# Graph-attention layer with residual layer norm: buffer count of the query-window pool in the two-group step pipeline

A Trainium2 kernel in Tile, reviewed for correctness before it was run.

## The reference

~~~python
import numpy as np
import jax
import jax.numpy as jnp
def _softmax(x, axis=-1):
    return jax.nn.softmax(x, axis=axis)
def _gelu(x):
    return jax.nn.gelu(x, approximate=True)
def _silu(x):
    return jax.nn.silu(x)
def _sigmoid(x):
    return jax.nn.sigmoid(x)
def _layernorm(x, axis=-1, eps=1e-05):
    m = jnp.mean(x, axis=axis, keepdims=True)
    v = jnp.var(x, axis=axis, keepdims=True)
    return (x - m) / jnp.sqrt(v + eps)
def _scatter_add(tgt, idx, src, axis=0):
    return tgt.at[idx].add(src)
def _segment_sum(src, seg, n):
    return jax.ops.segment_sum(src, seg, n)
kernel_name = 'mk_gnn_resnorm_d1_gnn_r8_220b8f'
def setup_inputs(seed: int=0):
    np.random.seed(seed)
    _w = jnp.asarray
    def _rec_inputs():
        import jax
        import jax.numpy as jnp
        _gk = jax.random.key(seed)
        x = -0.0005121 + 1.001 * jax.random.normal(jax.random.fold_in(_gk, 1), (6250, 64), jnp.float32)
        _s = jax.random.randint(jax.random.fold_in(_gk, 2), (100000,), 0, 6250, jnp.int32)
        _d = jax.random.randint(jax.random.fold_in(_gk, 3), (100000,), 0, 6250, jnp.int32)
        _loop = jnp.arange(6250, dtype=jnp.int32)
        src = jnp.concatenate([_s, _d, _loop])
        dst = jnp.concatenate([_d, _s, _loop])
        _o = jnp.argsort(dst, stable=True)
        src = src[_o]
        dst = dst[_o]
        edge_attr_64 = -8.16379e-05 + 0.999858 * jax.random.normal(jax.random.fold_in(_gk, 11), (206250, 64), jnp.float32)
        return (x, src, dst, edge_attr_64)
    x, src, dst, edge_attr_64 = _rec_inputs()
    def _L0_gnn_setup():
        import jax, jax.numpy as jnp
        import numpy as np
        N = 6250
        EG = 200000
        IN = 64
        OUT = 64
        H = 4
        D = OUT // H
        key = jax.random.key(seed)
        ks = jax.random.split(key, 12)
        s = 1.0 / np.sqrt(IN)
        return {'x': jax.random.normal(ks[0], (N, IN), jnp.float32), 'edge_attr': jax.random.normal(ks[1], (EG, IN), jnp.float32), 'edge_index': jax.random.randint(ks[2], (2, EG), 0, N, jnp.int32), 'Wq': jax.random.uniform(ks[3], (OUT, IN), jnp.float32, -s, s), 'bq': jax.random.uniform(ks[4], (OUT,), jnp.float32, -s, s), 'Wk': jax.random.uniform(ks[5], (OUT, IN), jnp.float32, -s, s), 'bk': jax.random.uniform(ks[6], (OUT,), jnp.float32, -s, s), 'We': jax.random.uniform(ks[7], (OUT, IN), jnp.float32, -s, s), 'be': jax.random.uniform(ks[8], (OUT,), jnp.float32, -s, s), 'Wv': jax.random.uniform(ks[9], (OUT, IN), jnp.float32, -s, s), 'bv': jax.random.uniform(ks[10], (OUT,), jnp.float32, -s, s)}
    _L0_gnn_all = _L0_gnn_setup()
    _L0_gnn_in = {k: v for k, v in _L0_gnn_all.items() if k in ('Wq', 'bq', 'Wk', 'bk', 'We', 'be', 'Wv', 'bv')}
    del _L0_gnn_all
    return {'x': x, 'src': src, 'dst': dst, 'edge_attr_64': edge_attr_64, 'L0_gnn_Wq': _L0_gnn_in['Wq'], 'L0_gnn_bq': _L0_gnn_in['bq'], 'L0_gnn_Wk': _L0_gnn_in['Wk'], 'L0_gnn_bk': _L0_gnn_in['bk'], 'L0_gnn_We': _L0_gnn_in['We'], 'L0_gnn_be': _L0_gnn_in['be'], 'L0_gnn_Wv': _L0_gnn_in['Wv'], 'L0_gnn_bv': _L0_gnn_in['bv']}
def reference(x, src, dst, edge_attr_64, L0_gnn_Wq, L0_gnn_bq, L0_gnn_Wk, L0_gnn_bk, L0_gnn_We, L0_gnn_be, L0_gnn_Wv, L0_gnn_bv):
    import jax
    import jax.numpy as jnp
    def _L0_gnn_ref(x, edge_attr, edge_index, Wq, bq, Wk, bk, We, be, Wv, bv):
        import jax, jax.numpy as jnp
        import numpy as np
        N = 6250
        EG = 200000
        IN = 64
        OUT = 64
        H = 4
        D = OUT // H
        n = x.shape[0]
        Qh = (x @ Wq.T + bq).reshape(n, H, D)
        Kh = (x @ Wk.T + bk).reshape(n, H, D)
        Vh = (x @ Wv.T + bv).reshape(n, H, D)
        Ee = (edge_attr @ We.T + be).reshape(-1, H, D)
        src = edge_index[0]
        dst = edge_index[1]
        score = (Kh[src] * Qh[dst] * (1.0 / np.sqrt(D)) * Ee).sum(-1)
        score = jnp.exp(jnp.clip(score, -5.0, 5.0))
        msg = Vh[src] * score[..., None]
        wV = jax.ops.segment_sum(msg, dst, num_segments=n)
        return wV.reshape(n, H * D)
    edge_index = jnp.stack([src, dst])
    x = _layernorm(x + _L0_gnn_ref(x, edge_attr_64, edge_index, L0_gnn_Wq, L0_gnn_bq, L0_gnn_Wk, L0_gnn_bk, L0_gnn_We, L0_gnn_be, L0_gnn_Wv, L0_gnn_bv), axis=-1)
    return x
_drawn_inputs = setup_inputs
def setup_inputs(seed=0):
    import zlib
    import numpy as np
    out = dict(_drawn_inputs(seed))
    spreads = {}
    factors = {'L0_gnn_bq': 2.919}
    for name, (base, spread) in spreads.items():
        noise = np.random.default_rng([zlib.crc32(name.encode()), seed]).standard_normal(out[name].shape)
        drawn = base * np.exp(spread * noise) if base else spread * noise
        out[name] = jnp.asarray(drawn.astype(out[name].dtype))
    for name, factor in factors.items():
        out[name] = (out[name] * factor).astype(out[name].dtype)
    return out
~~~

## The kernel before

This version deadlocked:

~~~text
DeadlockException: Deadlock detected!
Tile qw_1271 (needed by I-1272, InstDMACopy from kernel.py::127) is waiting for a slot of tag 'qw' (without tag= or offset=, a tile's tag is its name) of pool 'windows' (bufs=6); all of that tag's slots are held by qw_1147, qw_1149, qw_666, qw_668, qw_670, qw_672.
Tile pq_1412 (needed by I-1413, InstMatmult from kernel.py::401) is waiting for a slot of tag 'pq' (without tag= or offset=, a tile's tag is its name) of pool 'psum' (bufs=1); all of that tag's slots are held by pq_1275.
If the tiles on a line above must be live at the same time, raise bufs= for their tag or give some of them another tag.
  line 717, in kernel: with tile.TileContext(nc) as tc:
~~~

~~~python
from contextlib import ExitStack
import concourse.bass as bass
import concourse.tile as tile
from concourse import mybir
from concourse._compat import with_exitstack
F32 = mybir.dt.float32
BF16 = mybir.dt.bfloat16
I32 = mybir.dt.int32
AF = mybir.ActivationFunctionType
OP = mybir.AluOpType
AX = mybir.AxisListType
P = 128
N = 6250
C = 64
H = 4
D = C // H
E = 206250
T = -(-E // P)
G = 8
NG = -(-T // G)
STEPS = [(g, 2) for g in range(0, NG - 8, 2)] + [(g, 1) for g in range(NG - 8, NG)]
NS = len(STEPS)
NR2 = 112
LG = 2
RG = 16
NB = 50
NR = P * NB
RING = 8
STEP = 31
SLACK = 27
BATCHES = 16, 32, 47
KEYS = 26 * 8
W = 42
CB = 10
KVB = 5
XG = 4
TB = 4
T0 = 3
M0 = 16
MA = 16
AHEAD = 3
PAD = N
SPARE = N + 1
TABLES = 4
BIG = N // P
REST = N - BIG * P
def tiles_of(g):
    return min(G, T - g * G)
def tiles_in(s):
    return sum(tiles_of(g) for g in groups_of(s))
def groups_of(s):
    return range(STEPS[s][0], STEPS[s][0] + STEPS[s][1])
PICKED = [s + AHEAD for s in range(M0, NS, 2) if s + AHEAD < NS and STEPS[s + AHEAD][1] == 2]
def about_where(g):
    return STEP * g + g // 32
def layer_norm(nc, pool, acc, p, b):
    mean = pool.tile([P, b], F32, name="mean")[:p]
    nc.vector.tensor_reduce(mean, acc, axis=AX.X, op=OP.add)
    nc.vector.tensor_scalar(mean, mean, 1.0 / C, None, op0=OP.mult)
    nc.vector.tensor_sub(acc, acc, mean[:, :, None].to_broadcast([p, b, C]))
    sq = pool.tile([P, b, C], F32, name="sq")[:p]
    nc.scalar.activation(sq, acc, AF.Square)
    var = pool.tile([P, b], F32, name="var")[:p]
    nc.vector.tensor_reduce(var, sq, axis=AX.X, op=OP.add)
    nc.vector.tensor_scalar(var, var, 1.0 / C, 1e-5, op0=OP.mult, op1=OP.add)
    nc.scalar.activation(var, var, AF.Sqrt)
    nc.vector.reciprocal(var, var)
    nc.vector.tensor_mul(acc, acc, var[:, :, None].to_broadcast([p, b, C]))
@with_exitstack
def tile_gnn(ctx: ExitStack, tc: tile.TileContext, x, xT, wT, bias, beT, weT, eT, src, dst, dst_rows,
             out):
    nc = tc.nc
    consts = ctx.enter_context(tc.tile_pool(name="consts", bufs=1))
    dram = ctx.enter_context(tc.tile_pool(name="dram", bufs=1, space=bass.MemoryType.DRAM))
    ctx.enter_context(tc.manual_schedule())
    kv_tab = dram.tile([NR, 2 * C], F32, name="kv_tab")
    q3_tab = dram.tile([NR, 3 * C], BF16, name="q3_tab")
    kv_v = kv_tab.rearrange("(p b) c -> p b c", p=P)
    q3_v = q3_tab.rearrange("(p b) (i c) -> p b i c", p=P, i=3)
    src_i = consts.tile([P, T], I32, name="src_i")
    dst_i = consts.tile([P, T], I32, name="dst_i")
    kvs = [consts.tile([P, 2 * G, 2 * C], F32, name=f"kv{i}") for i in range(KVB)]
    def kv_of(g):
        s = max(s for s in range(NS) if STEPS[s][0] <= g)
        j = (g - STEPS[s][0]) * G
        return kvs[s % KVB][:, j:j + G, :]
    diff = consts.tile([P, P], I32, name="diff")
    nc.gpsimd.iota(diff, pattern=[[1, P]], base=0, channel_multiplier=-1)
    col_i = consts.tile([P, P], I32, name="col_i")
    nc.gpsimd.iota(col_i, pattern=[[1, P]], base=0, channel_multiplier=0)
    row_i = consts.tile([P, 1], I32, name="row_i")
    nc.gpsimd.iota(row_i, pattern=[[0, 1]], base=0, channel_multiplier=1)
    ident = consts.tile([P, P], F32, name="ident")
    ident_b = consts.tile([P, P], BF16, name="ident_b")
    row = consts.tile([P, 1], F32, name="row")
    row3 = consts.tile([P, 1], F32, name="row3")
    ones_b = consts.tile([3, P], BF16, name="ones_b")
    key = consts.tile([P, T], BF16, name="key")
    node_i = consts.tile([P, NB], I32, name="node_i")
    key_i = consts.tile([P, KEYS], I32, name="key_i")
    base = consts.tile([2, NR2], I32, name="base")
    above = consts.tile([P, 7, 32], F32, name="above")
    below = consts.tile([P, 7, 32], F32, name="below")
    key_rows = consts.tile([NR2, 2, G * P], BF16, name="key_rows")
    n_wide = consts.tile([1, 1], I32, name="n_wide")
    we_sb = consts.tile([P, 2 * C], F32, name="we_sb")
    be_p = consts.tile([3, G, C], BF16, name="be_p")
    acc = consts.tile([P, RING, 4, C], F32, name="acc")
    loads = ctx.enter_context(tc.tile_pool(name="loads", bufs=4))
    windows = ctx.enter_context(tc.tile_pool(name="windows", bufs=6))
    ET, QW, at = {}, {}, {}
    def fetch_edges(q):
        lo, hi = q * LG * G // 2, min((q + 1) * LG * G, T) // 2
        et = loads.tile([P, LG * G // 2, P], F32, name="et")
        nc.sync.dma_start(et[:, :hi - lo, :], eT[:, lo:hi, :])
        for g in range(q * LG, min((q + 1) * LG, NG)):
            ET[g] = et[:, (g % LG) * G // 2:(g % LG + 1) * G // 2, :]
    def fetch_queries(g):
        if g % RG == 0:
            for i in range(2):
                _, vs = nc.values_load_multi_w_load_instructions(
                    base[i:i + 1, g // 2:(g + RG) // 2], engines=[mybir.EngineType.SP], min_val=0,
                    max_val=N, skip_runtime_bounds_check_because="the least of some destinations")
                for k, v in enumerate(vs):
                    at[g + 2 * k + i] = v
        QW[g] = windows.tile([3 * W, C], BF16, name="qw")
        nc.sync.dma_start(QW[g], q3_tab[bass.ds(at[g], W), :].rearrange("n (i c) -> (n i) c", i=3))
    with tc.tile_pool(name="nodes", bufs=1) as nodes, \
            tc.tile_pool(name="chunks", bufs=3) as chunks, \
            tc.tile_pool(name="npsum", bufs=4, space=bass.MemoryType.PSUM) as npsum:
        nc.vector.memset(acc, 0.0)
        about_i = nodes.tile([NG // 2, 2], I32, name="about_i")
        nc.gpsimd.iota(about_i, pattern=[[STEP, 2]], base=0, channel_multiplier=2 * STEP)
        from_i = nodes.tile([P, 7, 32], I32, name="from_i")
        nc.gpsimd.iota(from_i, pattern=[[32 * STEP + 1, 7], [STEP, 32]], base=P - SLACK,
                       channel_multiplier=0)
        nc.gpsimd.iota(node_i, pattern=[[1, NB]], base=0, channel_multiplier=NB)
        over_i = nodes.tile([P, 6], I32, name="over_i")
        nc.gpsimd.iota(over_i, pattern=[[-16, 6]], base=-16, channel_multiplier=1)
        three_i = nodes.tile([P, W], I32, name="three_i")
        nc.gpsimd.iota(three_i, pattern=[[-3, W]], base=-3, channel_multiplier=1)
        src_x = nodes.tile([P, XG * G], I32, name="src_x")
        nc.scalar.dma_start(src_x, src[:, :XG * G])
        w_sb = nodes.tile([C + 1, 3 * C], F32, name="w_sb")
        nc.sync.dma_start(w_sb[:C, :], wT)
        nc.sync.dma_start(w_sb[C:C + 1, :], bias)
        xT_sb = nodes.tile([C + 1, NR], F32, name="xT_sb")
        rows_i = nodes.tile([NR2, 2, G * P], I32, name="rows_i")
        for i in range(NB // CB):
            s = slice(i * CB * P, (i + 1) * CB * P)
            (nc.scalar, nc.sync)[i % 2].dma_start(xT_sb[:C, s], xT[:, s])
            nc.vector.memset(xT_sb[C:C + 1, s], 1.0)
            if i == 0:
                nc.vector.tensor_scalar(w_sb[:, :C], w_sb[:, :C], 1.0 / D ** 0.5, None, op0=OP.mult)
        wkv = nodes.tile([P, 2, 2 * C], F32, name="wkv")
        nc.vector.memset(wkv, 0.0)
        for i in range(2):
            nc.sync.dma_start(wkv[i * C:(i + 1) * C, i, :], wT[:, :2 * C])
        bkv = nodes.tile([3, 2 * C], F32, name="bkv")
        nc.sync.dma_start(bkv, bias[:, :2 * C].to_broadcast([3, 2 * C]))
        be_sb = nodes.tile([3, C], F32, name="be_sb")
        nc.sync.dma_start(be_sb, beT.to_broadcast([3, C]))
        nc.vector.memset(we_sb, 0.0)
        nc.sync.dma_start(we_sb[:C, :C], weT)
        nc.sync.dma_start(we_sb[C:, C:], weT)
        XS = [nodes.tile([P, G, C], F32, name=f"xs{g}") for g in range(XG)]
        for g in range(XG):
            for j in range(G):
                nc.gpsimd.indirect_dma_start(
                    out=XS[g][:, j, :], out_offset=None, in_=x[:, :],
                    in_offset=bass.IndirectOffsetOnAxis(ap=src_x[:, g * G + j:g * G + j + 1], axis=0))
        nc.vector.tensor_scalar(ident, diff, 0.0, None, op0=OP.is_equal)
        nc.vector.tensor_copy(ident_b, ident)
        nc.vector.tensor_copy(row, row_i)
        about = nodes.tile([NG // 2, 2], F32, name="about")
        nc.vector.tensor_copy(about, about_i)
        over = nodes.tile([P, 6], F32, name="over")
        nc.vector.tensor_scalar(over, over_i, -0.5, None, op0=OP.is_gt)
        more32 = nodes.tile([P, 1], F32, name="more32")
        nc.vector.tensor_reduce(more32, over, axis=AX.X, op=OP.add)
        nc.vector.tensor_scalar(about, about, more32[:NG // 2], None, op0=OP.add)
        three = nodes.tile([P, W], F32, name="three")
        nc.vector.tensor_scalar(three, three_i, -0.5, None, op0=OP.is_gt)
        nc.vector.tensor_reduce(row3, three, axis=AX.X, op=OP.add)
        nc.vector.tensor_scalar(row3, row3, 3.0, None, op0=OP.mult)
        nc.vector.memset(ones_b, 1.0)
        bkv_p = nodes.tile([3, G // 2, 2 * C], BF16, name="bkv_p")
        def three_parts(out_, values, n, times):
            part = nodes.tile([3, n], BF16, name="part", bufs=2)
            mask = nodes.tile([3, 1], F32, name="mask", bufs=2)
            cut = nodes.tile([3, n], F32, name="cut", bufs=2)
            nc.vector.memset(cut, 0.0)
            for i in range(3):
                nc.vector.tensor_copy(part, values)
                nc.vector.tensor_scalar(mask, row[:3], float(i), None, op0=OP.is_equal)
                nc.vector.scalar_tensor_tensor(cut, part, mask, cut, op0=OP.mult, op1=OP.add)
                if i < 2:
                    nc.vector.tensor_sub(values, values, part)
            nc.vector.tensor_copy(out_, cut[:, None, :].to_broadcast([3, times, n]))
        def weights():
            nc.vector.tensor_scalar(wkv[:, :, :C], wkv[:, :, :C], 1.0 / D ** 0.5, None, op0=OP.mult)
            nc.vector.tensor_scalar(bkv[:, :C], bkv[:, :C], 1.0 / D ** 0.5, None, op0=OP.mult)
            three_parts(bkv_p, bkv, 2 * C, G // 2)
        most = nodes.tile([NR2, 2], F32, name="most")
        least = nodes.tile([NR2, 2], F32, name="least")
        def destinations():
            turned = npsum.tile([2, NR2], F32, name="ps")
            nc.tensor.transpose(turned, least, ident[:NR2, :NR2])
            nc.vector.tensor_copy(base, turned)
            nc.vector.tensor_sub(most, most, least)
            nc.vector.tensor_scalar(most, most, W - 0.5, None, op0=OP.is_gt)
            off = nodes.tile([NG // 2, 2], F32, name="off")
            nc.vector.tensor_sub(about, least[:NG // 2], about)
            nc.vector.tensor_scalar(off, about, SLACK + 0.5, None, op0=OP.is_gt)
            nc.vector.tensor_add(most[:NG // 2], most[:NG // 2], off)
            nc.vector.tensor_scalar(off, about, -SLACK - 0.5, None, op0=OP.is_lt)
            nc.vector.tensor_add(most[:NG // 2], most[:NG // 2], off)
            wide = nodes.tile([NR2, 1], F32, name="wide")
            nc.vector.tensor_reduce(wide, most, axis=AX.X, op=OP.add)
            one = nodes.tile([NR2, 1], F32, name="one")
            nc.vector.memset(one, 1.0)
            for i in range(2):
                nc.vector.tensor_scalar(key_rows[:, i], rows_i[:, i], least[:, i:i + 1], 3.0,
                                        op0=OP.subtract, op1=OP.mult)
            return wide, one
        def masks():
            nc.vector.tensor_scalar(from_i, from_i, P - 1, None, op0=OP.bitwise_and)
            from_f = nodes.tile([P, 7, 32], F32, name="from_f")
            nc.vector.tensor_copy(from_f, from_i)
            nc.vector.tensor_scalar(above, from_f, row, None, op0=OP.is_le)
            nc.vector.tensor_scalar(below, from_f, row, None, op0=OP.is_gt)
        q3 = nodes.tile([P, NB, 3, C], BF16, name="q3")
        for i in range(NB // CB):
            bs = slice(i * CB, (i + 1) * CB)
            kv_sb = chunks.tile([P, CB, 2 * C], F32, name="kv_sb")
            for b in range(0, CB, 2):
                ps = npsum.tile([P, 2, 2 * C], F32, name="ps")
                for u in range(2):
                    c0 = (i * CB + b + u) * P
                    nc.tensor.matmul(ps[:, u, :], xT_sb[:, c0:c0 + P], w_sb[:, :2 * C], start=True,
                                     stop=True)
                nc.scalar.activation(kv_sb[:, b:b + 2, :], ps, AF.Copy)
            nc.sync.dma_start(kv_v[:, bs, :], kv_sb)
            if i == 0:
                nc.sync.dma_start(rows_i, dst_rows)
        nc.sync.dma_start(src_i, src)
        nc.sync.dma_start(dst_i, dst)
        for b in range(RING):
            nc.sync.dma_start(acc[:, b, 3, :], x[b * P:(b + 1) * P, :])
        for q in range(2):
            fetch_edges(q)
        weights()
        nc.vector.tensor_reduce(most, rows_i, axis=AX.X, op=OP.max)
        nc.vector.tensor_reduce(least, rows_i, axis=AX.X, op=OP.min)
        wide, one = destinations()
        late = []
        def rest_of_q():
            q, two = late.pop(0)
            nc.scalar.activation(q3[:, two, 1], q, AF.Copy)
            nc.vector.tensor_sub(q3[:, two, 2], q, q3[:, two, 1])
        for i in range(NB // CB):
            for b in range(0, CB, 2):
                two = slice(i * CB + b, i * CB + b + 2)
                ps = npsum.tile([P, 2, 2 * C], F32, name="ps")
                q = ps[:, :, :C]
                for u in range(2):
                    c0 = (i * CB + b + u) * P
                    nc.tensor.matmul(q[:, u, :], xT_sb[:, c0:c0 + P], w_sb[:, 2 * C:], start=True,
                                     stop=True)
                nc.scalar.activation(q3[:, two, 0], q, AF.Copy)
                nc.vector.tensor_sub(q, q, q3[:, two, 0])
                late.append((q, two))
                if len(late) > 1:
                    rest_of_q()
            if late and b == CB - 2:
                rest_of_q()
            bs = slice(i * CB, (i + 1) * CB)
            nc.sync.dma_start(q3_v[:, bs], q3[:, bs])
        three_parts(be_p, be_sb, C, G)
        masks()
        pw = npsum.tile([1, 1], F32, name="ps")
        nc.tensor.matmul(pw, wide, one, start=True, stop=True)
        nc.vector.tensor_copy(n_wide, pw)
        for g in range(4):
            fetch_queries(g)
        for g in range(XG):
            for h in range(2):
                tp = npsum.tile([P, 2, P], F32, name="tp", bufs=2)
                for u in range(2):
                    j = 4 * h + 2 * u
                    nc.tensor.transpose(tp[:, u, :],
                                        XS[g][:, j:j + 2, :].rearrange("p j c -> p (j c)"), ident)
                xe = nodes.tile([P, 2, P], F32, name="xe", bufs=2)
                nc.scalar.activation(xe, tp, AF.Copy)
                pv = npsum.tile([P, 4, 2 * C], F32, name="pv", bufs=2)
                nc.tensor.matmul(pv, ones_b, bkv_p, start=True, stop=False, skip_group_check=True)
                for u in range(2):
                    nc.tensor.matmul(pv[:, 2 * u:2 * u + 2, :], xe[:, u, :], wkv, start=False,
                                     stop=u == 1, skip_group_check=True)
                nc.scalar.activation(kv_of(g)[:, 4 * h:4 * h + 4, :], pv, AF.Copy)
    def edge_values(pe, et, n):
        nc.tensor.matmul(pe[:, :n, :], ones_b, be_p[:, :n, :], start=True, stop=False,
                         skip_group_check=True)
        for u in range(n // 2):
            nc.tensor.matmul(pe[:, 2 * u:2 * u + 2, :], et[:, u, :], we_sb, start=False,
                             stop=u == n // 2 - 1, skip_group_check=True)
    def keys(t0):
        n = min(KEYS, T - t0)
        nc.vector.tensor_scalar(key_i[:, :n], dst_i[:, t0:t0 + n], P - 1, None, op0=OP.bitwise_and)
        nc.vector.tensor_copy(key[:, t0:t0 + n], key_i[:, :n])
    def gather_kv(g, j):
        t = g * G + j
        nc.gpsimd.indirect_dma_start(
            out=kv_of(g)[:, j, :], out_offset=None, in_=kv_tab[:, :],
            in_offset=bass.IndirectOffsetOnAxis(ap=src_i[:, t:t + 1], axis=0))
    for g in range(XG, 2 * KVB - 2):
        for j in range(G):
            gather_kv(g, j)
    rv = nc.values_load(n_wide[0:1, 0:1], min_val=0, max_val=NR2 * 4)
    with tc.If(rv == 0) as branch:
        with tc.tile_pool(name="work", bufs=2) as work, \
                tc.tile_pool(name="accp", bufs=1) as accp, \
                tc.tile_pool(name="fixed", bufs=1, space=bass.MemoryType.PSUM) as fixed, \
                tc.tile_pool(name="psum", bufs=1, space=bass.MemoryType.PSUM) as psum:
            TO, OH, PE, PQ, M3, PA = ({} for _ in range(6))
            small = fixed.tile([P, P + 2 * G * H + 3 * C], F32, name="small")
            col, score_all, pa = small[:, :P], small[:, P:P + 2 * G * H], small[:, P + 2 * G * H:]
            pa = pa.rearrange("p (i c) -> p i c", i=3)
            nc.vector.tensor_copy(col, col_i)
            parts = accp.tile([P, NB, 3, 2 * C], BF16, name="parts")
            node = accp.tile([P, NB], F32, name="node")
            nc.vector.tensor_copy(node, node_i)
            src_f = accp.tile([P, len(PICKED)], F32, name="src_f")
            t0 = STEPS[PICKED[0]][0] * G + 2 * G - 1
            nc.vector.tensor_copy(
                src_f, src_i[:, t0:t0 + 4 * G * (len(PICKED) - 1) + 1:4 * G])
            pick = fixed.tile([P, 4 * P], F32, name="pick")
            from_b, rows3 = pick[:, :P], pick[:, P:].rearrange("p (i c) -> p i c", i=3)
            HOT = {}
            def table_parts(b):
                n = min(TB, NB - b)
                raw = work.tile([P, TB, 2 * C], F32, name="raw", bufs=1)
                nc.sync.dma_start(raw[:, :n], kv_v[:, b:b + n, :])
                rest = pick[:, :n * 2 * C].rearrange("p (b c) -> p b c", b=n)
                nc.scalar.activation(rest, raw[:, :n], AF.Copy)
                nc.scalar.activation(parts[:, b:b + n, 0], raw[:, :n], AF.Copy)
                return rest
            def table_parts_rest(b, rest):
                n = min(TB, NB - b)
                nc.vector.tensor_sub(rest, rest, parts[:, b:b + n, 0])
                nc.scalar.activation(parts[:, b:b + n, 1], rest, AF.Copy)
                nc.vector.tensor_sub(parts[:, b:b + n, 2], rest, parts[:, b:b + n, 1])
            def sources(k):
                nc.tensor.transpose(from_b, src_f[:, k:k + 1].to_broadcast([P, P]), ident)
            def hots(half):
                HOT[half] = work.tile([P, NB // 2, P], BF16, name="hot", bufs=1)
                bs = slice(half * NB // 2, (half + 1) * NB // 2)
                nc.vector.tensor_tensor(HOT[half], from_b[:, None, :].to_broadcast([P, NB // 2, P]),
                                        node[:, bs, None].to_broadcast([P, NB // 2, P]),
                                        op=OP.is_equal)
            def picks(half, lo, hi):
                for i in range(lo, hi):
                    b = half * NB // 2 + i
                    nc.tensor.matmul(rows3, HOT[half][:, i, :], parts[:, b], start=b == 0,
                                     stop=b == NB - 1)
            def picked(k):
                nc.vector.tensor_reduce(kvs[PICKED[k] % KVB][:, 2 * G - 1, :],
                                        rows3.rearrange("p i c -> p c i"), axis=AX.X, op=OP.add)
            def gather(s):
                for g in groups_of(s):
                    for j in range(tiles_of(g)):
                        if not (s in PICKED and g == STEPS[s][0] + 1 and j == G - 1):
                            gather_kv(g, j)
            def spread(g):
                pb = psum.tile([P, G, P], F32, name="pb")
                for b in range(0, tiles_of(g), 4):
                    nc.tensor.matmul(pb[:, b:b + 4, :],
                                     ident_b[:NR2, g // 2:g // 2 + 1].to_broadcast([NR2, P]),
                                     key_rows[:, g % 2, b * P:(b + 4) * P], start=True, stop=True)
                return pb
            def edges(s, k):
                g = STEPS[s][0] + k
                if k == 0:
                    PE[s] = psum.tile([P, 2 * G, C], F32, name="pe")
                edge_values(PE[s][:, k * G:(k + 1) * G], ET[g], tiles_of(g))
            def onehot_rows(g, pb):
                n = tiles_of(g)
                TO[g] = work.tile([3 * W, G, P], BF16, name="to", bufs=3)
                nc.vector.tensor_scalar(TO[g][:, :n, :], pb[:3 * W, :n, :], row3[:3 * W], None,
                                        op0=OP.is_equal)
            def onehot_edges(s):
                n, t0 = tiles_in(s), STEPS[s][0] * G
                OH[s] = work.tile([P, 2 * G, P], BF16, name="of")
                nc.vector.tensor_tensor(OH[s][:, :n, :], col[:, None, :].to_broadcast([P, n, P]),
                                        key[:, t0:t0 + n, None].to_broadcast([P, n, P]),
                                        op=OP.is_equal)
            def queries(s):
                PQ[s] = psum.tile([P, 2 * G, C], F32, name="pq")
                for g in groups_of(s):
                    for j in range(tiles_of(g)):
                        nc.tensor.matmul(PQ[s][:, (g - STEPS[s][0]) * G + j, :], TO[g][:, j, :], QW[g],
                                         start=True, stop=True)
            def products(s):
                n = tiles_in(s)
                prod = work.tile([P, 2 * G, C], F32, name="prod", bufs=1)
                nc.vector.tensor_mul(prod[:, :n, :], kvs[s % KVB][:, :n, :C], PQ[s][:, :n, :])
                nc.vector.tensor_mul(prod[:, :n, :], prod[:, :n, :], PE[s][:, :n, :])
                return prod
            def scores(s, prod):
                n = tiles_in(s)
                score = score_all[:, :n * H].rearrange("p (g h) -> p g h", h=H)
                nc.vector.tensor_reduce(score, prod[:, :n, :].rearrange("p g (h d) -> p g h d", h=H),
                                        axis=AX.X, op=OP.add)
                nc.vector.tensor_scalar(score, score, -5.0, 5.0, op0=OP.max, op1=OP.min)
                nc.scalar.activation(score, score, AF.Exp)
                return score
            def message(s, score):
                n = tiles_in(s)
                M3[s] = work.tile([P, 2 * G, 3, C], BF16, name="msg3")
                msg = PQ[s]
                nc.vector.tensor_mul(msg[:, :n, :].rearrange("p g (h d) -> p g h d", h=H),
                                     kvs[s % KVB][:, :n, C:].rearrange("p g (h d) -> p g h d", h=H),
                                     score[:, :, :, None].to_broadcast([P, n, H, D]))
                nc.scalar.activation(M3[s][:, :n, 0, :], msg[:, :n, :], AF.Copy)
                return msg
            def message_rest(s, msg):
                n = tiles_in(s)
                nc.vector.tensor_sub(msg[:, :n, :], msg[:, :n, :], M3[s][:, :n, 0, :])
                nc.scalar.activation(M3[s][:, :n, 1, :], msg[:, :n, :], AF.Copy)
            def message_last(s, msg):
                n = tiles_in(s)
                nc.vector.tensor_sub(M3[s][:, :n, 2, :], msg[:, :n, :], M3[s][:, :n, 1, :])
            def sums(s):
                n = tiles_in(s)
                PA[s] = pa
                for j in range(n):
                    nc.tensor.matmul(PA[s], OH[s][:, j, :], M3[s][:, j], start=j == 0, stop=j == n - 1)
            def mask_of(mask, s):
                g = STEPS[s][0]
                return mask[:, g // 32, g % 32:g % 32 + 1]
            def first_row(s):
                return about_where(STEPS[s][0]) - SLACK
            def add(s):
                b = first_row(s) // P
                for k, mask in ((b, above), (b + 1, below)):
                    if 0 <= k < BIG + 1:
                        slot = acc[:, k % RING, :3]
                        nc.vector.scalar_tensor_tensor(slot, PA[s], mask_of(mask, s), slot,
                                                       op0=OP.mult, op1=OP.add)
            B = BIG + 1
            y = accp.tile([P, B, C], F32, name="y")
            stats = accp.tile([P, B, 2], F32, name="stats")
            rstd = accp.tile([P, B], F32, name="rstd")
            due = {b: min([s for s in range(NS) if first_row(s) >= (b + 1) * P] + [NS])
                   for b in range(B)}
            assert due[B - 3] <= NS - 4 and due[B - 2] < NS and first_row(NS - 1) // P == B - 1
            assert BATCHES[-1] == B - 2
            def close(b):
                slot = acc[:, b % RING]
                nc.vector.tensor_reduce(y[:, b, :], slot.rearrange("p i c -> p c i"), axis=AX.X,
                                        op=OP.add)
                if b + RING < B:
                    nc.vector.memset(slot[:, :3], 0.0)
                    n = P if b + RING < BIG else REST
                    nc.sync.dma_start(slot[:n, 3], x[(b + RING) * P:(b + RING) * P + n, :])
            def spreads(b):
                six = work.tile([P, 6], F32, name="six")
                nc.vector.bn_stats(six, y[:, b, :])
                nc.vector.bn_aggr(stats[:, b, :], six)
            def roots(lo, hi):
                nc.vector.tensor_scalar(rstd[:, lo:hi], stats[:, lo:hi, 1], 1e-5, None, op0=OP.add)
                nc.scalar.activation(rstd[:, lo:hi], rstd[:, lo:hi], AF.Sqrt)
            def scales(lo, hi):
                nc.vector.reciprocal(rstd[:, lo:hi], rstd[:, lo:hi])
            def norm(b):
                nc.vector.tensor_scalar(y[:, b, :], y[:, b, :], stats[:, b, 0:1], rstd[:, b:b + 1],
                                        op0=OP.subtract, op1=OP.mult)
                n = P if b < BIG else REST
                nc.sync.dma_start(out[b * P:b * P + n, :], y[:n, b, :])
            def last_add(s):
                t = work.tile([P, C], F32, name="t")
                nc.vector.tensor_reduce(t, PA[s].rearrange("p i c -> p c i"), axis=AX.X, op=OP.add)
                nc.vector.scalar_tensor_tensor(y[:, B - 1, :], t, mask_of(above, s), y[:, B - 1, :],
                                               op0=OP.mult, op1=OP.add)
            closed, scaled, normed = 0, 0, 0
            keys(0)
            for k, g in enumerate(groups_of(0)):
                onehot_rows(g, spread(g))
                edges(0, k)
            onehot_edges(0)
            for s in range(NS):
                more = s + 1 < NS
                for g in groups_of(s):
                    if g % LG == 0 and g + 2 * LG < NG:
                        fetch_edges(g // LG + 2)
                if s + 2 < NS:
                    for g in groups_of(s + 2):
                        fetch_queries(g)
                queries(s)
                nexts = list(groups_of(s + 1)) if more else []
                if more:
                    pb = spread(nexts[0])
                if s:
                    sums(s - 1)
                k, half = (s - M0) // 2, (s - M0) % 2
                picking = s >= M0 and k < len(PICKED)
                if picking:
                    picks(half, 0, MA)
                making = (s - T0) * TB
                if 0 <= making < NB:
                    rest = table_parts(making)
                prod = products(s)
                if more:
                    edges(s + 1, 0)
                score = scores(s, prod)
                if more:
                    onehot_rows(nexts[0], pb)
                    if nexts[1:]:
                        pb = spread(nexts[1])
                        edges(s + 1, 1)
                if picking:
                    picks(half, MA, NB // 2)
                if s >= M0 - 1 and half and k + 1 < len(PICKED):
                    sources(k + 1)
                msg = message(s, score)
                if s + KVB - 1 < NS:
                    gather(s + KVB - 1)
                if nexts[1:]:
                    onehot_rows(nexts[1], pb)
                if s and not more:
                    add(s - 1)
                    close(B - 2)
                message_rest(s, msg)
                if more:
                    if nexts[0] * G % KEYS == 0:
                        keys(nexts[0] * G)
                    onehot_edges(s + 1)
                else:
                    spreads(B - 2)
                message_last(s, msg)
                if more:
                    if s:
                        add(s - 1)
                    while closed < B - 2 and due[closed] <= s:
                        close(closed)
                        spreads(closed)
                        closed += 1
                    if closed in BATCHES and closed > scaled:
                        roots(scaled, closed)
                        scales(scaled, closed)
                        scaled = closed
                    for _ in range(3):
                        if normed < scaled:
                            norm(normed)
                            normed += 1
                if 0 <= making < NB:
                    table_parts_rest(making, rest)
                if picking and half:
                    picked(k)
                if s >= M0 - 1 and (half == 0 and picking or half and k + 1 < len(PICKED)):
                    hots(1 - half)
            assert normed == B - 2
            sums(NS - 1)
            roots(B - 2, B - 1)
            close(B - 1)
            scales(B - 2, B - 1)
            norm(B - 2)
            last_add(NS - 1)
            spreads(B - 1)
            roots(B - 1, B)
            scales(B - 1, B)
            norm(B - 1)
    with branch.Else():
        sums = [dram.tile([NR, C], F32, name=f"sums{i}") for i in range(TABLES)]
        with tc.tile_pool(name="gconsts", bufs=1) as gc, \
                tc.tile_pool(name="gloads", bufs=3) as loads, \
                tc.tile_pool(name="ggath", bufs=4) as gath, \
                tc.tile_pool(name="gwork", bufs=2) as work, \
                tc.tile_pool(name="gpsum", bufs=2, space=bass.MemoryType.PSUM) as psum:
            zeros = gc.tile([P, NB * C], F32, name="zeros")
            nc.vector.memset(zeros, 0.0)
            for s in sums:
                nc.scalar.dma_start(s.rearrange("(p n) c -> p (n c)", p=P), zeros)
            q_tab = dram.tile([NR, C], F32, name="q_tab")
            q_sb = gc.tile([P, NB, C], F32, name="q_sb")
            parts = gc.tile([P, NB, 3, C], BF16, name="parts")
            nc.sync.dma_start(parts, q3_v)
            nc.vector.tensor_add(q_sb, parts[:, :, 1], parts[:, :, 2])
            nc.vector.tensor_add(q_sb, q_sb, parts[:, :, 0])
            nc.sync.dma_start(q_tab.rearrange("(p b) c -> p b c", p=P), q_sb)
            upto = gc.tile([P, P], F32, name="upto")
            nc.vector.tensor_scalar(upto, diff, 0.0, None, op0=OP.is_le)
            spare = gc.tile([P, 1], F32, name="spare")
            nc.vector.tensor_scalar(spare, row, float(SPARE), None, op0=OP.add)
            dst_f = gc.tile([P, T], F32, name="dst_f")
            nc.vector.tensor_copy(dst_f, dst_i)
            dst_s = gc.tile([P, T], F32, name="dst_s")
            nc.vector.tensor_scalar(dst_s, dst_f, spare, None, op0=OP.subtract)
            ET, Q, AGG, IDX = {}, {}, {}, {}
            def load(g):
                n = tiles_of(g) // 2
                ET[g] = loads.tile([P, G // 2, P], F32, name="get")
                nc.sync.dma_start(ET[g][:, :n, :], eT[:, g * G // 2:g * G // 2 + n, :])
            def gather(g, j):
                if j == 0:
                    Q[g] = gath.tile([P, G, C], F32, name="gq")
                t = g * G + j
                if g >= 2 * KVB - 2:
                    gather_kv(g, j)
                nc.gpsimd.indirect_dma_start(
                    out=Q[g][:, j, :], out_offset=None, in_=q_tab[:, :],
                    in_offset=bass.IndirectOffsetOnAxis(ap=dst_i[:, t:t + 1], axis=0))
            def scatter(g, j):
                nc.gpsimd.indirect_dma_start(
                    out=sums[(g * G + j) % TABLES][:, :],
                    out_offset=bass.IndirectOffsetOnAxis(ap=IDX[g][:, j:j + 1], axis=0),
                    in_=AGG[g][:, j, :], in_offset=None, compute_op=OP.add)
            def compute(g):
                n = tiles_of(g)
                t0 = g * G
                same = work.tile([P, G, P], F32, name="same")
                count = work.tile([P, G], F32, name="count")
                for b in range(n // 4):
                    pb = psum.tile([P, 4, P], F32, name="gpb")
                    for i in range(4):
                        t = t0 + 4 * b + i
                        nc.tensor.transpose(pb[:, i, :], dst_f[:, t:t + 1].to_broadcast([P, P]), ident)
                    for i in range(4):
                        j = 4 * b + i
                        nc.vector.scalar_tensor_tensor(
                            same[:, j, :], pb[:, i, :], dst_f[:, t0 + j:t0 + j + 1], upto,
                            op0=OP.is_equal, op1=OP.mult, accum_out=count[:, j:j + 1])
                rows = work.tile([P, G], F32, name="rows")
                nc.vector.scalar_tensor_tensor(rows[:, :n], count[:, :n], 1.0, dst_s[:, t0:t0 + n],
                                               op0=OP.is_equal, op1=OP.mult)
                IDX[g] = work.tile([P, G], I32, name="idx", bufs=3)
                nc.vector.tensor_scalar(IDX[g][:, :n], rows[:, :n], spare, None, op0=OP.add)
                pe = psum.tile([P, G, C], F32, name="gpe")
                edge_values(pe, ET[g], n)
                prod = work.tile([P, G, C], F32, name="gprod")
                nc.vector.tensor_mul(prod[:, :n, :], kv_of(g)[:, :n, :C], Q[g][:, :n, :])
                nc.vector.tensor_mul(prod[:, :n, :], prod[:, :n, :], pe[:, :n, :])
                score = work.tile([P, G, H], F32, name="gscore")
                nc.vector.tensor_reduce(score[:, :n, :],
                                        prod[:, :n, :].rearrange("p g (h d) -> p g h d", h=H),
                                        axis=AX.X, op=OP.add)
                nc.vector.tensor_scalar(score[:, :n, :], score[:, :n, :], -5.0, 5.0,
                                        op0=OP.max, op1=OP.min)
                nc.scalar.activation(score[:, :n, :], score[:, :n, :], AF.Exp)
                AGG[g] = work.tile([P, G, C], F32, name="agg", bufs=3)
                msg = work.tile([P, G, C], F32, name="gmsg")
                nc.vector.tensor_mul(msg[:, :n, :].rearrange("p g (h d) -> p g h d", h=H),
                                     kv_of(g)[:, :n, C:].rearrange("p g (h d) -> p g h d", h=H),
                                     score[:, :n, :, None].to_broadcast([P, n, H, D]))
                pa = psum.tile([P, G, C], F32, name="gpa")
                for j in range(n):
                    nc.tensor.matmul(pa[:, j, :], same[:, j, :], msg[:, j, :], start=True, stop=True)
                nc.scalar.activation(AGG[g][:, :n, :], pa[:, :n, :], AF.Copy)
            for g in range(2):
                load(g)
                for j in range(tiles_of(g)):
                    gather(g, j)
            for g in range(NG + 1):
                if g + 2 < NG:
                    load(g + 2)
                if g < NG:
                    compute(g)
                for j in range(G):
                    if g + 2 < NG and j < tiles_of(g + 2):
                        gather(g + 2, j)
                    if g and j < tiles_of(g - 1):
                        scatter(g - 1, j)
        with tc.tile_pool(name="last", bufs=1) as last:
            B = BIG + 1
            def both(move, side, ap):
                move(side[:, :BIG, :], ap[:P * BIG, :].rearrange("(p n) c -> p n c", p=P))
                move(side[:REST, BIG, :], ap[P * BIG:N, :])
            acc = last.tile([P, B, C], F32, name="gacc")
            nc.vector.memset(acc[:, BIG, :], 0.0)
            both(nc.sync.dma_start, acc, x)
            for i, s in enumerate(sums):
                part = last.tile([P, B, C], F32, name="part", bufs=2)
                nc.vector.memset(part[:, BIG, :], 0.0)
                both((nc.sync, nc.scalar)[i % 2].dma_start, part, s)
                nc.vector.tensor_add(acc, acc, part)
            layer_norm(nc, last, acc, P, B)
            nc.sync.dma_start(out[:P * BIG, :].rearrange("(p n) c -> p n c", p=P), acc[:, :BIG, :])
            nc.sync.dma_start(out[P * BIG:N, :], acc[:REST, BIG, :])
def kernel(x, src, dst, edge_attr_64, L0_gnn_Wq, L0_gnn_bq, L0_gnn_Wk, L0_gnn_bk,
           L0_gnn_We, L0_gnn_be, L0_gnn_Wv, L0_gnn_bv):
    import numpy as np
    import concourse.bacc as bacc
    from concourse.bass_utils import run_bass_kernel_spmd
    def padded(a, n, value=0):
        a = np.asarray(a)
        return np.concatenate([a, np.full((n - a.shape[0], *a.shape[1:]), value, a.dtype)])
    def whole(a):
        return np.ascontiguousarray(np.asarray(a))
    x = whole(x)
    edges = padded(edge_attr_64, P * T).reshape(T // 2, 2, P, C)
    arrays = {
        "in_x": x,
        "in_xT": whole(padded(x, NR).reshape(P, NB, C).transpose(2, 1, 0)).reshape(C, NR),
        "in_wT": whole(np.concatenate([np.asarray(w).T for w in (L0_gnn_Wk, L0_gnn_Wv, L0_gnn_Wq)], 1)),
        "in_bias": np.concatenate([np.asarray(b) for b in (L0_gnn_bk, L0_gnn_bv, L0_gnn_bq)])[None],
        "in_be": whole(L0_gnn_be)[None],
        "in_weT": whole(np.asarray(L0_gnn_We).T),
        "in_eT": whole(edges.transpose(1, 3, 0, 2)).reshape(P, T // 2, P),
        "in_src": whole(padded(src, P * T).reshape(T, P).T),
        "in_dst": whole(padded(dst, P * T, PAD).reshape(T, P).T),
        "in_dst_rows": padded(dst, NR2 * 2 * G * P, PAD).reshape(NR2, 2, G * P),
    }
    nc = bacc.Bacc("TRN2", target_bir_lowering=False, num_devices=1)
    args = [nc.dram_tensor(n, a.shape, mybir.dt.from_np(a.dtype), kind="ExternalInput").ap()
            for n, a in arrays.items()]
    args.append(nc.dram_tensor("out", (N, C), F32, kind="ExternalOutput").ap())
    with tile.TileContext(nc) as tc:
        tile_gnn(tc, *args)
    return run_bass_kernel_spmd(nc, [arrays], core_ids=[0]).results[0]["out"]
~~~

## The change

The kernel gathers key/value rows per edge and spreads query rows to edges with one-hot matmuls over a 42-row window. It sums messages per destination with a second one-hot, then closes 128-node blocks with a layer norm. Steps now handle two groups of eight tiles, so four query windows are fetched before the branch and two more per step inside it. The change gives the `windows` pool eight slots, so the windows fetched ahead fit beside the four early ones.

~~~diff
--- before.py
+++ after.py
@@ -106,9 +106,9 @@
     we_sb = consts.tile([P, 2 * C], F32, name="we_sb")
     be_p = consts.tile([3, G, C], BF16, name="be_p")
     acc = consts.tile([P, RING, 4, C], F32, name="acc")
     loads = ctx.enter_context(tc.tile_pool(name="loads", bufs=4))
-    windows = ctx.enter_context(tc.tile_pool(name="windows", bufs=6))
+    windows = ctx.enter_context(tc.tile_pool(name="windows", bufs=8))
     ET, QW, at = {}, {}, {}
     def fetch_edges(q):
         lo, hi = q * LG * G // 2, min((q + 1) * LG * G, T) // 2
         et = loads.tile([P, LG * G // 2, P], F32, name="et")
~~~

## The check

The check is the build for the chip, then a run in the instruction-level simulator with its race detector on. The run must end, and the outputs must be finite and agree with the reference within bounds. The ways it can end:

A. it passes
B. a data race: two accesses to the same memory (SBUF, PSUM or DRAM) that nothing orders, a PSUM bank conflict among them
C. a semaphore race: a wait that different increments can meet, or an increment or clear that is not ordered with a wait and can change what the wait sees
D. deadlock or hang: instructions wait on each other for ever, whether the build finds the cycle, the simulator stops, or the run times out
E. NaN or inf turns up in an output or on the way
F. wrong values: finite, but they differ from the reference by more than the check allows
G. a read of memory that was never written or still holds another tile's data, or an access out of bounds
H. the build refuses the kernel: no space, an operand or instruction that the hardware rules do not allow, or a check of the builder such as low-precision accumulation
I. the chip stops the program with an error

## The review, before the run

**Slots of `qw`.** The deadlock report shows qw_666..672 (groups 0–3) still held at step 1, although `queries(0)` had read two of them. They are allocated before `tc.If`, which fits a release only after the branch. Six slots therefore left two rotating, and eight leave four.
- Step 0 takes slots for groups 4,5 and step 1 for groups 6,7.
- Step 2 asks for group 8 while 4–7 are live. It must wait for `queries(2)`, which stands a few instructions later on TensorE.
- `queries(2)` needs only QW[4], QW[5], TO[4], TO[5] and the `pq` slot freed by `message_last(1)`. None of these comes after the blocked fetch on SP.

Before the change the wait reached across a whole step; now it ends inside the step. The report does not fully explain why pq_1275 stayed held, so some deadlock risk remains.

**Other slots.**
- `et`: two early tiles are held and two rotate. q=s+2 reuses the slot freed by `edges(s)` at step s-1. In the one-group tail, q=99 waits for `edges(98, 0)` in the same step, which does not need it.
- `to` (3), `of` and `msg3` (2), `raw` and `hot` (1) close.
- PSUM: pb, pe and pq take 2 banks each, `small` and `pick` one each, so 8.
- SBUF in the branch is about 186 KB; the change adds 256 B.

**Found safe.**
- Destination span: from about-27 to about+99 within a two-group step, under 128. The masks `above`/`below` agree with it.
- Block closing: block 46 closes at step 98. Fifteen norms at three per step finish at 102, so `normed == B - 2` holds.
- `key_rows` values reach 123, exact in bf16. Three-part bf16 splits are used for Q, messages and biases.
- No VectorE instruction has two PSUM tensor inputs.
- `start=True` on `pa` clears only written-bits in its bank; `col` and `score_all` keep their data (the Trainium skill, PSUM page).

**Least trusted: the `pick` bank.** It has three uses:
- scratch, `rest = pick[:, :n * 2 * C]`, in `table_parts`;
- `from_b = pick[:, :P]`, written by `sources`;
- `rows3`, columns 128–511.

`table_parts` runs while `making = (s - T0) * TB` is below 50. With T0=3 and TB=4 that is steps 3 to 15, with making=48 and n=2 at step 15. `sources(k + 1)` runs under `s >= M0 - 1 and half`. With M0=16, at s=15, k=-1 and half=1, so `sources(0)` also runs at step 15.

Program order inside step 15:
1. `table_parts(48)` fills `pick[:, :256]` with blocks 48 and 49 of the K/V table.
2. `sources(0)` transposes source ids into `pick[:, :128]`, over block 48.
3. `table_parts_rest(48, rest)` computes `rest - parts[..., 0]` in place, then parts 1 and 2.
4. `hots(0)` compares `from_b` with `node`.

Tile orders these faithfully, so there is no race; the data is wrong.
- Block 48's three parts now add up to source ids (up to 6249) instead of K/V. This affects every picked edge whose source is 48 mod 50.
- `from_b` for k=0 has become id minus a bf16 K/V value, so `is_equal` almost never matches. `hots(1)` at step 16 reads the same damage, and `picked(0)` writes nearly zero rows into `kvs[4][:, 15, :]`.

PICKED has 39 tiles of 128 edges. The first tile loses its messages, hitting about four or five nodes because destinations are sorted. About 97 of the other picked edges carry V values in the thousands. Roughly 100 of 6250 rows come out with errors of order one after the layer norm. The clip before Exp and the layer norm keep everything finite.

This depends on the `rv == 0` branch being taken. With W=42 against about 31 nodes per group and a slack of 27, random edges should take it.

Chances: A 8%, B 2%, C 1%, D 21%, E 2%, F 60%, G 2%, H 3%, I 1%.

Forecast: F

## The result

The version gave wrong values.

~~~text
output 0 (6250, 64): relative error 1.508e-01 (under 2e-2 is asked for); farthest at (3852, 32): 2.6955223083496094 for -2.4995174407958984
~~~

## The repair

A later version passed the same check. Against the failing version:

~~~diff
--- before.py
+++ after.py
@@ -35,7 +35,7 @@
 KVB = 5
 XG = 4
 TB = 4
-T0 = 3
+T0 = 2
 M0 = 16
 MA = 16
 AHEAD = 3
~~~

## Why

The fault is an overlap in time between two uses of one PSUM tile, `pick`. It comes from `T0 = 3` together with `M0 = 16`.

`table_parts` runs while `0 <= making < NB`, with `making = (s - T0) * TB`. With T0 = 3, TB = 4 and NB = 50, that is steps 3 to 15. At step 15 `making` is 48 and `n` is 2, so `rest = pick[:, :n * 2 * C]` covers columns 0–255. Blocks 48 and 49 of the K/V table stand there.

`sources(k + 1)` runs under `s >= M0 - 1 and half and k + 1 < len(PICKED)`. At step 15, `k = (15 - 16) // 2 = -1` and `half = 1`, so `sources(0)` runs too. It transposes 128 source ids into `from_b`, which is `pick[:, :P]`. That is exactly block 48's scratch.

The order in the step is as follows:
1. `rest = table_parts(making)` copies the table into the scratch and writes `parts[..., 0]` from `raw`.
2. `sources(k + 1)` overwrites columns 0–127.
3. `table_parts_rest(making, rest)` subtracts `parts[:, b:b + n, 0]` in place and writes parts 1 and 2.
4. `hots(1 - half)` compares `from_b` with `node`.

Two things are damaged. For block 48 the three parts now sum, up to rounding, to the source id in each column, since hi + (id − hi) = id. Every edge of the later picked tiles whose source is 48 mod 50 then receives ids up to 6249 as its key and value row. Separately, `from_b` for the first picked tile has become id minus a bf16 table value. `is_equal` then almost never holds, in `hots(0)` at step 15 and in `hots(1)` at step 16. `picked(0)` therefore writes rows that are nearly zero.

All four steps touch the same tile and are ordered as the code is written. Nothing is raced, unwritten or out of bounds. The clip before Exp and the layer norm keep everything finite, so only the comparison objects.

The size of the error fits. `PICKED` has 39 tiles of 128 edges. In the 38 later tiles about 97 edges have such a source. Destinations are sorted, with 33 edges each on average, so these edges fall on roughly 75 distinct rows. If the relative error is an L2 ratio and the damaged rows are unrelated to the right ones, it is about sqrt(2 · 75 / 6250) ≈ 0.155. The tool reports 1.508e-01.

The first picked tile is tile 319, with destinations near 1240. The farthest row, 3852, therefore belongs to the block 48 damage. At the mean degree it lies close to tile 991, which is also picked.

The repair sets `T0 = 2`. Now `making` is 48 at step 14, and at step 15 it is 52, so `table_parts` no longer runs. All reads of `rest` come before the first `sources(0)`, and `parts` is complete before `picks` begins at step 16. This removes the overlap and does not merely silence the check. It is the only changed line, and the later version passed.

The change under review, `bufs=8` for `windows`, did not create the fault. `T0`, `M0` and the `pick` layout were already in the deadlocked version, which never ran. This version built and ran, so eight slots did end the deadlock, and the repair keeps them. `T0` is used only inside the `rv == 0` branch, so the run took that branch.

The evidence does not settle how many rows were wrong, how the error divides between the two kinds of damage, or how the tool defines its relative error.

## On a chip

A chip should give the same wrong rows, without any error. The four steps overwrite and read `pick` in the order the code states, so nothing depends on the simulator's checks; this rests on the code alone.

## The review in hindsight

The review named the cause and the letter. The deciding step was to list every use of the `pick` bank and put step numbers on the two conditions: "With M0=16, at s=15, k=-1 and half=1, so `sources(0)` also runs at step 15." It then followed the order inside that step and saw that the accesses were ordered, which turned a suspected conflict into wrong data. It also judged, rightly but with some doubt left, that eight window slots would let the build through.

One real flaw lies in the estimate. "Roughly 100 of 6250 rows" takes each of about 97 bad edges as its own row. Destinations are sorted, and a tile of 128 edges covers about five nodes, so several bad edges can share one row. About 75 rows is the better estimate, and if the relative error is an L2 ratio it agrees more closely with the reported figure.

The explanation of the earlier deadlock was left open for `pq_1275`. The result does not fill that gap.

## What to carry to other kernels

When a scratch tile serves two phases through different views, work out the last trip of the first phase and the first trip of the second from the constants, and include any prologue trip such as `M0 - 1`. Dependency tracking orders overlapping accesses as written; it does not notice that one value overwrote another that was still needed. When a change only lets a deadlocked kernel build, review the whole kernel, because none of its values has been compared yet.
